# A change to a kernel

A Trainium2 kernel in raw Bass. Each change is traced through the code before it is run; then its result is given, and at the end why.

## The inputs

From the reference program:

~~~python
kernel_name = 'mk_xattn_ffn_d1_seqx_r4_8e2e26'
~~~

The reference program's inputs, by name, type and shape:

~~~text
x: float32 [4, 512, 256]
ctx_768: float32 [4, 512, 192]
L0_xattn_Wq: float32 [256, 256]
L0_xattn_bq: float32 [256]
L0_xattn_Wk: float32 [192, 256]
L0_xattn_bk: float32 [256]
L0_xattn_Wv: float32 [192, 256]
L0_xattn_bv: float32 [256]
L0_ffn_Wr: float32 [8, 256]
L0_ffn_W1: float32 [8, 1024, 256]
L0_ffn_b1: float32 [8, 1024]
L0_ffn_W2: float32 [8, 256, 1024]
L0_ffn_b2: float32 [8, 256]
~~~

## The kernel

This version passes the check below. Parts that the changes do not touch are left out, as marked.

~~~python
import math
from contextlib import ExitStack
import concourse.bass as bass
from concourse import mybir
F32 = mybir.dt.float32
F16 = mybir.dt.float16
BF16 = mybir.dt.bfloat16
I32 = mybir.dt.int32
ALU = mybir.AluOpType
ACT = mybir.ActivationFunctionType
AX = mybir.AxisListType
P = 128
B, LQ, D = 4, 512, 256
LK, TXT = 512, 192
E, M = 8, 1024
EPS = 1e-5
LEAST = -3e38
SCALE = float(D) ** -0.5
QT = LQ // P
KT = LK // P
NT = B * QT
DC = D // P
MC = M // P
TXT2 = TXT - P
FEAT = TXT + 1
PART = [P, FEAT - P]
N = NT * P
META = 4
ROW = D + META
TR = 2 * P
REGION = TR + N
UNITS = 2 * E
RING = 4
STAGE = list(range(RING + 1)) + [(u - RING - 1) % RING for u in range(RING + 1, UNITS)]
XBUF = 3
WARM2 = 5
MQ = MC // 4
EARLY = -(-(2 * (B - 1) * LQ - E * (TR - 1)) // TR)
BLOCKS = (2 * N - EARLY * TR + E * (P - 1)) // P
SINGLES = E - 1
PAIRS = (BLOCKS - SINGLES) // 2
LATE = PAIRS + SINGLES
SLOTS = EARLY + LATE
SEG = 2 * E
XB = 2
MB = 4
WARM = 14
def expert_tiles():
    pairs = list(range(EARLY + PAIRS))
    singles = list(range(EARLY + PAIRS, SLOTS))
    alone = EARLY + PAIRS - SINGLES - 1
    return pairs[:alone] + [s for both in zip(pairs[alone:-1], singles) for s in both] + pairs[-1:]
TILES = expert_tiles()
NTILES = len(TILES)
def is_pair(t):
    return TILES[t] < EARLY + PAIRS
def halves(t):
    return 2 if is_pair(t) else 1
def width(t):
    return P * halves(t)
def chunks(t):
    return MQ * 2 // halves(t)
def groups(t):
    return MC // chunks(t)
BEFORE = [sum(halves(k) for k in range(t)) for t in range(NTILES + 1)]
GROUPS = [sum(groups(k) for k in range(t)) for t in range(NTILES + 1)]
# ... lines 67 to 77 left out
            order += steps("logits", b - 1, 1)
# ... lines 79 to 89 left out
def build(nc, x, ctxT, WqT, bq, WkT, WvB, WrT, W1T, b1, W2T, b2, rows, out):
    uses = projection_order()
    with ExitStack() as ctx:
        def psum(name, shape, dt=F32):
            return ctx.enter_context(nc.psum_tensor(name, shape, dt))
        def sem(name):
            return ctx.enter_context(nc.semaphore(name))
        def sb(name, shape, dt=F32, scope=ctx):
            return scope.enter_context(nc.sbuf_tensor(name, shape, dt))
# ... lines 99 to 103 left out
        before = sb("before", [P, P], BF16)
# ... lines 105 to 114 left out
        slot_no = sb("slot_no", [P, EARLY])
# ... lines 116 to 119 left out
        expert_no = sb("expert_no", [P, E])
        seg_no = sb("seg_no", [P, SEG])
        none = sb("none", [P, SEG])
# ... lines 123 to 130 left out
        base = sb("base", [P, E])
        nextrow = sb("nextrow", [P, B + 1, E])
        expert_of = sb("expert_of", [P, SLOTS], I32)
        row_of = sb("row_of", [P, SLOTS], I32)
        rank_of = sb("rank_of", [P, SLOTS])
        again = sb("again", [P, SLOTS])
        have, whole, units, pairs = (sb(name, [P, E], I32) for name in ("have", "whole", "units", "pairs"))
        whole_f, last_whole, first_whole, left, took, rest, start_row, odd = (
            sb(name, [P, E]) for name in
            ("whole_f", "last_whole", "first_whole", "left", "took", "rest", "start_row", "odd"))
        lens, last_seg, first_seg, seg_row, seg_end = (
            sb(name, [P, SEG]) for name in ("lens", "last_seg", "first_seg", "seg_row", "seg_end"))
        pair_sum = sb("pair_sum", [P, 1])
        early_hot, early_row = (sb(name, [P, EARLY, E]) for name in ("early_hot", "early_row"))
        early_expert, early_at = (sb(name, [P, EARLY]) for name in ("early_expert", "early_at"))
        late_pos, late_seg, late_at, late_stop, late_offset, late_start, late_back, late_expert = (
            sb(name, [P, LATE]) for name in
# ... lines 148 to 172 left out
        staged = sa("staged", [P, RING, DC * M])
# ... lines 174 to 183 left out
        ctx_sb = [w[:, e, :].bitcast(F32).rearrange("p (c n) -> p c n", c=2) for w, e in ((w1h, E - 2), (w2l, E - 1))]
# ... lines 185 to 198 left out
        gh = sm("gh", [P, 2, MC, TR], F16)
# ... lines 200 to 213 left out
        ones_row = sem("ones_row")
# ... lines 215 to 227 left out
        stats2_ready = sem("stats2_ready")
# ... lines 229 to 231 left out
        ln2_var = sem("ln2_var")
        ln2_rstd = sem("ln2_rstd")
        xn2_ready = sem("xn2_ready")
        s_full = sem("s_full")
# ... lines 236 to 248 left out
        sent = [sem(f"sent{i}") for i in range(2)]
# ... lines 250 to 252 left out
        high_ready = sem("high_ready")
        low_ready = sem("low_ready")
        chain = sem("chain")
        tables_ready = sem("tables_ready")
# ... lines 257 to 266 left out
        g_high = sem("g_high")
# ... lines 268 to 283 left out
        def _(sp):
# ... lines 285 to 326 left out
            def load_rows(t):
                if t >= XB:
                    sp.wait_ge(h_full, GROUPS[t - XB + 1])
                if t >= MB:
                    sp.wait_ge(added, 16 * BEFORE[t - MB + 1])
                slot, wide = TILES[t], width(t)
                first = sp.value_load(row_of[0:1, slot:slot + 1], min_val=0, max_val=E * REGION - wide)
                sp.dma_start_transpose(xT[:, t % XB, :, 0:wide],
                                       rows[bass.ds(first, wide), 0:D].bitcast(F16)).then_inc(xt_in[t % XB], 16)
                sp.dma_start(xm[:, t % MB, 0:halves(t), :],
                             rows[bass.ds(first, wide), D:ROW].rearrange("(h p) d -> p h d", p=P)).then_inc(meta_in[t % MB], 16)
            sp.wait_ge(tables_ready, 1)
            sp.wait_ge(pads_set, 16 * E)
            sp.wait_ge(sent[0], 16 * QT * 4)
            sp.wait_ge(sent[1], 16 * QT * 2)
            load_rows(0)
            load_rows(1)
            sp.wait_ge(low_ready, UNITS)
            sp.dma_start(b2_sb[:], b2.partition_broadcast(P)).then_inc(b2_in, 16)
            for t in range(2, EARLY):
                load_rows(t)
            sp.wait_ge(tables_ready, 2)
            for i in range(2):
                sp.wait_ge(sent[i], 16 * QT * 4)
            for t in range(EARLY, NTILES):
                load_rows(t)
            sp.wait_ge(spare_set, 16)
            sp.wait_ge(stored, 16 * B)
            sp.wait_ge(added, 16 * BEFORE[NTILES])
        @block.gpsimd
        def _(pool):
# ... lines 358 to 371 left out
            exact = dict(allow_small_or_imprecise_dtypes=True)
            nc.gpsimd.iota(spare[:], pattern=[[P, 2]], base=N, channel_multiplier=1).then_inc(prep, 1)
            pool.wait_ge(prep, 4)
            nc.gpsimd.tensor_copy(send[0][:, 0:2, ROW - 1:ROW].bitcast(I32),
# ... lines 376 to 409 left out
            def send_rows(b, k, tiles=range(QT)):
                pool.wait_ge(gate_ready, b + 1)
                pool.wait_ge(row_split, 2 * (b + 1))
                for q in tiles:
                    pool.indirect_dma_start(out=rows, out_offset=bass.IndirectOffsetOnAxis(ap=place[:, b, k, q:q + 1], axis=0),
                                            in_=send[b % 2][:, q, :], in_offset=None).then_inc(sent[b % 2], 16)
# ... lines 416 to 438 left out
            def scatter(t):
                for r in range(halves(t)):
                    pool.wait_ge(y_ready, BEFORE[t] + r + 1)
                    if r == 0:
                        pool.wait_ge(added, 16 * (BEFORE[t] + r))
                    pool.indirect_dma_start(out=out, out_offset=bass.IndirectOffsetOnAxis(
                                                ap=xm[:, t % MB, r, META - 1:META].bitcast(I32), axis=0),
                                            in_=y2[:, t % 2, r, :], in_offset=None, compute_op=ALU.add).then_inc(added, 16)
            second_over_first(B - 1)
            pool.wait_ge(stored, 16 * (B - 1))
            pool.wait_ge(spare_set, 16)
            scatter(0)
            send_rows(B - 1, 0)
            send_rows(B - 1, 1)
            for t in range(1, EARLY):
                scatter(t)
            pool.wait_ge(stored, 16 * B)
            for t in range(EARLY, NTILES):
                scatter(t)
        @block.tensor
        def _(pe):
            pe.wait_ge(busy_set, 1)
            for k in range(WARM):
                nc.tensor.matmul(o_ps[0][:], busy[:, 0:P], busy[:], start=True, stop=True)
            def begin(use):
                n = uses[use]
                if n >= 2:
                    pe.wait_ge(proj_free[n % 2], n // 2)
                return proj[n % 2]
            def taken(use):
                pe.wait_ge(proj_free[uses[use] % 2], uses[use] // 2 + 1)
            def fold():
                pe.wait_ge(wqk_in, 32)
                for c in range(DC):
                    bank = begin(("a", 0, c))
# ... lines 474 to 538 left out
            def turn_normal(b):
                pe.wait_ge(xn2_ready, b + 1)
                turn_rows("x2t", b, xn2)
            def logits(b):
                pe.wait_ge(wr_in, 16)
                bank = begin(("logits", b, 0))
                taken(("x2t", b, 0))
                taken(("x2t", b, 1))
                for q in range(QT):
                    for c in range(DC):
                        i = nc.tensor.matmul(bank[:, q * E:(q + 1) * E], normT[:, c, q * P:(q + 1) * P],
                                             wr_sb[:, c, :], start=(c == 0), stop=(c == DC - 1))
                i.then_inc(proj_full, 1)
            def ranks(b):
                bank = begin(("rank", b, 0))
                pe.wait_ge(chosen_ready, b + 1)
                m = chosen[:].rearrange("p q e -> p (q e)")
                n = QT * E
                nc.tensor.matmul(bank[:, 0:n], before[:], m, start=True, stop=False, skip_group_check=True)
                for k in range(1, QT):
                    nc.tensor.matmul(bank[:, k * E:n], ones[:], m[:, 0:n - k * E], start=False, stop=False,
                                     skip_group_check=True)
                for k in range(QT):
                    i = nc.tensor.matmul(bank[:, n:n + E], ones[:], m[:, k * E:(k + 1) * E], start=False,
                                         stop=(k == QT - 1), skip_group_check=True)
                i.then_inc(proj_full, 1)
# ... lines 565 to 636 left out
            def second(t, e, r, m):
                n = BEFORE[t] + r
                if m == 0 and n >= 2:
                    pe.wait_ge(y_biased, n - 1)
                if r == 0 and m % chunks(t) == 0:
                    pe.wait_ge(gs_ready, split_of(t, m))
                parts = ((gh, w2h), (gh, w2l), (gl, w2h))
                for k, (l, w) in enumerate(parts):
# ... lines 645 to 649 left out
            def expert(t):
                slot = TILES[t]
                return pe.value_load(expert_of[0:1, slot:slot + 1], min_val=0, max_val=E - 1)
            pe.wait_ge(tables_ready, 1)
            now = expert(0)
            pe.wait_ge(low_ready, UNITS)
            for piece in range(2 * MC):
                hidden(0, now, piece)
            turn_normal(B - 1)
            logits(B - 1)
            for t in range(NTILES):
                then = None
                if t + 1 < NTILES:
                    if t + 1 == EARLY:
                        pe.wait_ge(tables_ready, 2)
                    then = expert(t + 1)
                    for piece in range(2 * MC):
                        hidden(t + 1, then, piece)
                for r in range(halves(t)):
                    for m in range(MC):
                        second(t, now, r, m)
                    if t == 0 and r == 0:
                        ranks(B - 1)
                now = then
        @block.scalar
        def _(act):
            act.dma_start(bq_sb[:], bq).then_inc(b_in, 16)
            act.dma_start(b1_sb[:], b1).then_inc(b_in, 16)
            def take(use, out_ap, in_ap, bias=None, scale=1.0):
                n = uses[use]
                if taken_by_vector(use):
                    return
                act.wait_ge(proj_full, n + 1)
                if bias is None:
                    nc.scalar.activation(out_ap, in_ap, ACT.Copy, scale=scale).then_inc(proj_free[n % 2], 1)
                else:
                    nc.scalar.activation(out_ap, in_ap, ACT.Identity, bias=bias, scale=scale).then_inc(proj_free[n % 2], 1)
            def soft(b, q):
                n = QT * b + q
                act.wait_ge(max_ready, n + 1)
                if n >= 2:
                    act.wait_ge(t_full, n - 1)
                nc.scalar.activation(probs[:, n % 2, :], s_ps[n % 2][:, 0:LK], ACT.Exp, bias=negmax[:, n:n + 1],
                                     accum_out=rowsum[:, n:n + 1]).then_inc(p_ready, 1)
# ... lines 694 to 718 left out
            def turned_rows(name, b):
                for c in range(DC):
                    take((name, b, c), normT[:, c, :], bank_of(name, b, c)[:])
# ... lines 722 to 727 left out
            def take_logits(b):
                take(("logits", b, 0), lg[:].rearrange("p a b -> p (a b)"), bank_of("logits", b, 0)[:, 0:QT * E])
# ... lines 730 to 786 left out
            nc.scalar.activation(warm[:, 1:2], warm[:, 0:1], ACT.Gelu).then_inc(warmed, 1)
            act.wait_ge(warmed, 1)
            act.wait_ge(tables_ready, 1)
            def gelus(t):
                slot = TILES[t]
                e = act.value_load(expert_of[0:1, slot:slot + 1], min_val=0, max_val=E - 1)
                for s in range(groups(t)):
                    group = GROUPS[t] + s
                    act.wait_ge(h_full, group + 1)
                    if t:
                        act.wait_ge(gs_ready, split_of(t - 1, (s + 1) * chunks(t) - 1))
                    for m in range(s * chunks(t), (s + 1) * chunks(t)):
                        at = (m % chunks(t)) * width(t)
                        i = nc.scalar.activation(g[:, m, 0:width(t)], h_ps[group % 4][:, at:at + width(t)], ACT.Gelu,
                                                 bias=b1_sb[:, bass.ds(e, 1), m:m + 1].rearrange("p a n -> p (a n)"),
                                                 scale=down[:, bass.ds(e * 2, 1), 0:1].rearrange("p a n -> p (a n)").bitcast(F32))
                    i.then_inc(g_ready, 1)
            for t in range(NTILES):
                if t == EARLY:
                    act.wait_ge(tables_ready, 2)
                gelus(t)
                if t == 0:
                    turned_rows("x2t", B - 1)
                    take_logits(B - 1)
        @block.vector
        def _(dve):
            links = [0]
            def link(ins):
                links[0] += 1
                ins.then_inc(chain, 1)
                dve.wait_ge(chain, links[0])
            def set_out():
                dve.wait_ge(b_in, 32)
                dve.wait_ge(consts, 1)
                link(nc.vector.tensor_tensor(b1q[:], b1_sb[:], b1_sb[:], ALU.mult))
                link(nc.vector.tensor_scalar(b1q[:], b1q[:], 4.0, None, ALU.mult))
                nc.vector.tensor_reduce(sq[:].rearrange("p (e k) c -> p e k c", k=2)[:, :, 0, 1], b1q[:], AX.X,
                                        ALU.add).then_inc(b1q_ready, 1)
                link(nc.vector.tensor_copy(nextrow[:, 0, :], base[:]))
            def query_bias():
                n = uses["qb", 0, 0]
                dve.wait_ge(proj_full, n + 1)
                nc.vector.tensor_scalar(qb_sb[:, 0:1], proj[n % 2][:, 0:1], SCALE, None, ALU.mult).then_inc(qb_ready, 1)
                nc.vector.tensor_scalar(qb_sb[0:PART[1], 1:2], proj[n % 2][0:PART[1], 1:2], SCALE, None,
                                        ALU.mult).then_inc(proj_free[n % 2], 1)
            def first_values(chunks):
                for k in chunks:
                    n = uses["v", 0, k]
                    dve.wait_ge(proj_full, n + 1)
                    nc.vector.tensor_copy(v_sb[:, k, :], proj[n % 2][:, 0:D]).then_inc(proj_free[n % 2], 1)
            def aggregate(which, b, ready, done):
                dve.wait_ge(ready, QT * (b + 1))
                for q in range(QT):
                    i = nc.vector.bn_aggr(mv[:, which, QT * b + q, :], stats[:, which, QT * b + q, :])
                link(i)
                tiles = slice(QT * b, QT * (b + 1))
                nc.vector.tensor_scalar(vare[:, which, tiles], mv[:, which, tiles, 1], EPS, None, ALU.add).then_inc(done, 1)
# ... lines 844 to 847 left out
            def ln1_moments(b):
                dve.wait_ge(x_in[b % XBUF], 16 * (b // XBUF + 1))
                for q in range(QT):
                    nc.vector.bn_stats(stats[:, 0, QT * b + q, :], x_sb[b % XBUF][:, q, :]).then_inc(stats1_ready, 1)
                aggregate(0, b, stats1_ready, ln_var)
            def ln1_apply(b):
                dve.wait_ge(ln_rstd, b + 1)
                if b:
                    dve.wait_ge(proj_full, uses["xt", b - 1, 1] + 1)
                for q in range(QT):
                    i = normal(0, b, q, xn[:, q, :], x_sb[b % XBUF][:, q, :])
                i.then_inc(xn_ready, 1)
            def ln2_apply(b):
                dve.wait_ge(ln2_rstd, b + 1)
                if b:
                    dve.wait_ge(proj_full, uses["x2t", b - 1, 1] + 1)
                    dve.wait_ge(row_split, 2 * b)
                for q in range(QT):
                    i = normal(1, b, q, xn2[:, q, :], x_sb[b % XBUF][:, q, :])
                i.then_inc(xn2_ready, 1)
            def row_max(b, q):
                n = QT * b + q
                dve.wait_ge(s_full, n + 1)
                nc.vector.tensor_reduce(negmax[:, n:n + 1], s_ps[n % 2][:, 0:LK], AX.X, ALU.max,
                                        negate=True).then_inc(max_ready, 1)
            def invert(b, q):
                n = QT * b + q
                dve.wait_ge(p_ready, n + 1)
                nc.vector.reciprocal(rowinv[:, n:n + 1], rowsum[:, n:n + 1]).then_inc(inv_ready, 1)
            def residual(b, q):
                n = QT * b + q
                dve.wait_ge(inv_ready, n + 1)
                dve.wait_ge(o_full, n + 1)
                nc.vector.scalar_tensor_tensor(out=x_sb[b % XBUF][:, q, :], in0=o_ps[n % 2][:, 0:D], scalar=rowinv[:, n:n + 1],
                                               in1=x_sb[b % XBUF][:, q, :], op0=ALU.mult, op1=ALU.add).then_inc(x2_ready, 1)
                dve.wait_ge(x2_ready, n + 1)
                nc.vector.bn_stats(stats[:, 1, n, :], x_sb[b % XBUF][:, q, :]).then_inc(stats2_ready, 1)
            def scale(e):
                n = uses["sum", e, 0]
                both = slice(2 * e, 2 * e + 2)
                sums = proj[n % 2][:, 0:4].rearrange("p (u c) -> p u c", c=2)
                dve.wait_ge(proj_full, n + 1)
                nc.vector.tensor_copy(total[:, both, :], sums).then_inc(proj_free[n % 2], 1)
                dve.wait_ge(proj_free[n % 2], n // 2 + 1)
                nc.vector.tensor_scalar(bound[:, both, 0], total[:, both, 0], 2.0, 2.0 ** -100, ALU.mult, ALU.max)
                link(nc.vector.scalar_tensor_tensor(out=bound[:, both, 1], in0=total[:, both, 0], scalar=4.0 * D,
                                                    in1=total[:, both, 1], op0=ALU.mult, op1=ALU.add))
                link(nc.vector.tensor_scalar(power[:, both, :], bound[:, both, :].bitcast(I32), 24, None, ALU.logical_shift_right))
                nc.vector.tensor_scalar(up[:, both, :], power[:, both, :], -2.0 ** 23, 205 * 2.0 ** 23, ALU.mult,
                                        ALU.add).then_inc(scale_ready, 1)
                link(nc.vector.tensor_scalar(down[:, both, :], power[:, both, :], 2.0 ** 23, 49 * 2.0 ** 23, ALU.mult, ALU.add))
            def low(u, parts=(0, 1)):
                dve.wait_ge(high_ready, u + 1)
                hi, lo = unit_tiles(u)
                for k in parts:
                    n = slice(k * M, (k + 1) * M)
                    i = nc.vector.scalar_tensor_tensor(out=lo[:, n], in0=stages[STAGE[u]][:, n], scalar=up[:, u, 0:1].bitcast(F32),
                                                       in1=hi[:, n], op0=ALU.mult, op1=ALU.subtract)
                if 1 in parts:
                    i.then_inc(low_ready, 1)
            def wide(a):
                return a.unsqueeze(2).to_broadcast([P, QT, E])
            def route_logits(b):
                n = uses["logits", b, 0]
                dve.wait_ge(proj_free[n % 2], n // 2 + 1)
                link(nc.vector.tensor_reduce(top[:], lg[:], AX.X, ALU.max))
                link(nc.vector.tensor_tensor(less_top[:], lg[:], wide(top[:]), ALU.subtract))
            def route_first(b):
                link(nc.vector.scalar_tensor_tensor(out=first_at[:], in0=less_top[:], scalar=0.0, in1=rank8[:],
                                                    op0=ALU.is_equal, op1=ALU.mult))
                link(nc.vector.tensor_reduce(first8[:], first_at[:], AX.X, ALU.max))
                link(nc.vector.tensor_tensor(first_one[:], rank8[:], wide(first8[:]), ALU.is_equal))
            def route_second(b):
                link(nc.vector.scalar_tensor_tensor(out=others[:], in0=first_one[:], scalar=LEAST,
                                                    in1=less_top[:], op0=ALU.mult, op1=ALU.add))
                nc.vector.tensor_reduce(gap[:], others[:], AX.X, ALU.max).then_inc(gap_ready, 1)
                dve.wait_ge(gap_ready, b + 1)
                link(nc.vector.tensor_tensor(second_at[:], others[:], wide(gap[:]), ALU.is_equal))
                link(nc.vector.tensor_tensor(second_at[:], second_at[:], rank8[:], ALU.mult))
                link(nc.vector.tensor_reduce(second8[:], second_at[:], AX.X, ALU.max))
                link(nc.vector.tensor_tensor(second_one[:], rank8[:], wide(second8[:]), ALU.is_equal))
                nc.vector.tensor_tensor(chosen[:], first_one[:], second_one[:], ALU.add).then_inc(chosen_ready, 1)
            def route_gates(b):
                if b >= 2:
                    dve.wait_ge(sent[b % 2], 32 * QT * (b // 2))
                if b == 0:
                    dve.wait_ge(pads_set, 16 * E)
                    dve.wait_ge(spare_set, 16)
                to = send[b % 2][:, :, D:ROW]
                nc.vector.tensor_copy(to[:, :, 2], first8[:])
                nc.vector.tensor_copy(to[:, :, 3].bitcast(I32), token[:, QT * b:QT * (b + 1)])
                dve.wait_ge(ratio_ready, b + 1)
                link(nc.vector.tensor_scalar(exp_sum[:], ratio[:], 1.0, None, ALU.add))
                link(nc.vector.reciprocal(exp_inv[:], exp_sum[:]))
                nc.vector.tensor_copy(to[:, :, 0], exp_inv[:])
                nc.vector.tensor_tensor(to[:, :, 1], ratio[:], exp_inv[:], ALU.mult)
            def route_places(b):
                n = uses["rank", b, 0]
                bank = proj[n % 2]
                dve.wait_ge(proj_full, n + 1)
                ahead = nextrow[:, b, :].unsqueeze(1).to_broadcast([P, QT, E])
                link(nc.vector.tensor_tensor(next_at[:], bank[:, 0:QT * E].rearrange("p (q e) -> p q e", e=E), ahead, ALU.add))
                nc.vector.tensor_tensor(nextrow[:, b + 1, :], bank[:, QT * E:QT * E + E], nextrow[:, b, :],
                                        ALU.add).then_inc(proj_free[n % 2], 1)
                nc.vector.tensor_tensor(place_of[:, 0], next_at[:], first_one[:], ALU.mult)
                link(nc.vector.tensor_tensor(place_of[:, 1], next_at[:], second_one[:], ALU.mult))
                link(nc.vector.tensor_reduce(place_sum[:], place_of[:], AX.X, ALU.add))
                nc.vector.tensor_copy(place[:, b, :, :], place_sum[:]).then_inc(gate_ready, 1)
            for k in range(2):
                nc.vector.memset(ctx_sb[k][TXT2:TXT2 + 1, 1, :], 1.0).then_inc(ones_row, 1)
            ln1_moments(0)
            ln1_apply(0)
# ... lines 960 to 1008 left out
                    aggregate(1, b, stats2_ready, ln2_var)
                    low(u + 2)
                    ln2_apply(b)
            def per_slot(a, n, k):
                return a.unsqueeze(2).to_broadcast([P, n, k])
            def per_part(a, n, k):
                return a.unsqueeze(1).to_broadcast([P, n, k])
            def early_table():
                link(nc.vector.tensor_tensor(have[:], nextrow[:, B - 1, :], base[:], ALU.subtract))
                link(nc.vector.tensor_scalar(whole[:], have[:], TR.bit_length() - 1, None, ALU.logical_shift_right))
                link(nc.vector.tensor_copy(whole_f[:], whole[:]))
                link(nc.vector.tensor_tensor_scan(last_whole[:], whole_f[:], none[:, 0:E], 0.0, ALU.add, ALU.add))
                link(nc.vector.tensor_tensor(first_whole[:], last_whole[:], whole_f[:], ALU.subtract))
                link(nc.vector.tensor_tensor(early_hot[:], per_slot(slot_no[:], EARLY, E), per_part(last_whole[:], EARLY, E), ALU.is_ge))
                link(nc.vector.tensor_reduce(early_expert[:], early_hot[:], AX.X, ALU.add))
                nc.vector.tensor_copy(expert_of[:, 0:EARLY], early_expert[:])
                nc.vector.tensor_scalar(rank_of[:, 0:EARLY], early_expert[:], -1.0, float(E), ALU.mult, ALU.add)
                link(nc.vector.scalar_tensor_tensor(out=start_row[:], in0=first_whole[:], scalar=-float(TR), in1=base[:],
                                                    op0=ALU.mult, op1=ALU.add))
                link(nc.vector.tensor_tensor(early_hot[:], per_slot(early_expert[:], EARLY, E), per_part(expert_no[:], EARLY, E), ALU.is_equal))
                link(nc.vector.tensor_tensor(early_row[:], early_hot[:], per_part(start_row[:], EARLY, E), ALU.mult))
                link(nc.vector.tensor_reduce(early_at[:], early_row[:], AX.X, ALU.add))
                nc.vector.tensor_tensor(row_of[:, 0:EARLY], early_at[:], slot_row[:], ALU.add).then_inc(tables_ready, 1)
                link(nc.vector.tensor_scalar(left[:], first_whole[:], -1.0, float(EARLY), ALU.mult, ALU.add))
                link(nc.vector.scalar_tensor_tensor(out=took[:], in0=left[:], scalar=0.0, in1=whole_f[:],
                                                    op0=ALU.max, op1=ALU.min))
                link(nc.vector.scalar_tensor_tensor(out=rest[:], in0=took[:], scalar=float(TR), in1=base[:],
                                                    op0=ALU.mult, op1=ALU.add))
            def late_table():
                end = nextrow[:, B, :]
                link(nc.vector.scalar_tensor_tensor(out=have[:], in0=end, scalar=float(P - 1), in1=rest[:],
                                                    op0=ALU.add, op1=ALU.subtract))
                nc.vector.tensor_scalar(units[:], have[:], P.bit_length() - 1, None, ALU.logical_shift_right)
                link(nc.vector.tensor_scalar(pairs[:], have[:], P.bit_length(), None, ALU.logical_shift_right))
                nc.vector.tensor_copy(odd[:], units[:])
                link(nc.vector.tensor_scalar(lens[:, 0:E], pairs[:], 2.0, None, ALU.mult))
                nc.vector.tensor_reduce(pair_sum[:], lens[:, 0:E], AX.X, ALU.add)
                link(nc.vector.tensor_tensor(lens[:, E:SEG], odd[:], lens[:, 0:E], ALU.subtract))
                nc.vector.tensor_scalar(pair_sum[:], pair_sum[:], 0.5, None, ALU.mult)
                link(nc.vector.tensor_tensor_scan(last_seg[:], lens[:], none[:], 0.0, ALU.add, ALU.add))
                link(nc.vector.tensor_tensor(first_seg[:], last_seg[:], lens[:], ALU.subtract))
                link(nc.vector.scalar_tensor_tensor(out=late_pos[:], in0=slot_min[:], scalar=pair_sum[:], in1=slot_add[:],
                                                    op0=ALU.min, op1=ALU.add))
                link(nc.vector.tensor_tensor(late_hot[:], per_slot(late_pos[:], LATE, SEG), per_part(last_seg[:], LATE, SEG), ALU.is_ge))
                nc.vector.tensor_tensor(odd[:], lens[:, 0:E], first_seg[:, E:SEG], ALU.subtract)
                nc.vector.scalar_tensor_tensor(out=seg_row[:, 0:E], in0=first_seg[:, 0:E], scalar=-float(P), in1=rest[:],
                                               op0=ALU.mult, op1=ALU.add)
                link(nc.vector.tensor_reduce(late_seg[:], late_hot[:], AX.X, ALU.add))
                nc.vector.scalar_tensor_tensor(out=seg_row[:, E:SEG], in0=odd[:], scalar=float(P), in1=rest[:],
                                               op0=ALU.mult, op1=ALU.add)
                link(nc.vector.tensor_scalar(late_seg[:], late_seg[:], float(SEG - 1), None, ALU.min))
                nc.vector.tensor_copy(seg_end[:].rearrange("p (k e) -> p k e", k=2), per_part(end, 2, E))
                link(nc.vector.tensor_tensor(late_hot[:], per_slot(late_seg[:], LATE, SEG), per_part(seg_no[:], LATE, SEG), ALU.is_equal))
                nc.vector.tensor_tensor(late_row[:], late_hot[:], per_part(seg_row[:], LATE, SEG), ALU.mult)
                link(nc.vector.tensor_tensor(late_end[:], late_hot[:], per_part(seg_end[:], LATE, SEG), ALU.mult))
                nc.vector.tensor_reduce(late_at[:], late_row[:], AX.X, ALU.add)
                link(nc.vector.tensor_reduce(late_stop[:], late_end[:], AX.X, ALU.add))
                nc.vector.scalar_tensor_tensor(out=late_offset[:], in0=late_pos[:], scalar=float(P), in1=late_at[:],
                                               op0=ALU.mult, op1=ALU.add)
                link(nc.vector.tensor_tensor(late_stop[:], late_stop[:], slot_wide[:], ALU.subtract))
                nc.vector.tensor_scalar(late_back[:], late_seg[:], float(E), -float(E), ALU.is_ge, ALU.mult)
                link(nc.vector.tensor_tensor(late_start[:], late_offset[:], late_stop[:], ALU.min))
                link(nc.vector.tensor_tensor(late_expert[:], late_seg[:], late_back[:], ALU.add))
                nc.vector.tensor_copy(expert_of[:, EARLY:SLOTS], late_expert[:])
                nc.vector.tensor_scalar(rank_of[:, EARLY:SLOTS], late_expert[:], -1.0, float(E), ALU.mult, ALU.add)
                nc.vector.tensor_tensor(again[:, EARLY:SLOTS], late_offset[:], late_start[:], ALU.subtract)
                nc.vector.tensor_copy(row_of[:, EARLY:SLOTS], late_start[:]).then_inc(tables_ready, 1)
            aggregate(1, B - 1, stats2_ready, ln2_var)
            early_table()
            low(UNITS - 2)
            low(UNITS - 1)
            for u in range(0, UNITS, 2):
                nc.vector.tensor_tensor(undo[:, u // 2:u // 2 + 1], down[:, u, 1:2].bitcast(F32),
                                        down[:, u + 1, 0:1].bitcast(F32), ALU.mult)
            dve.wait_ge(tables_ready, 1)
            def split(t, s, e):
                dve.wait_ge(g_ready, GROUPS[t] + s + 1)
                m, n = slice(s * chunks(t), (s + 1) * chunks(t)), slice(0, width(t))
                by = up[:, bass.ds(e * 2, 1), 1:2].rearrange("p a n -> p (a n)").bitcast(F32)
                nc.vector.tensor_scalar(gh[:, t % 2, m, n], g[:, m, n], by, None, ALU.mult).then_inc(g_high, 1)
                dve.wait_ge(g_high, GROUPS[t] + s + 1)
                nc.vector.scalar_tensor_tensor(out=gl[:, t % 2, m, n], in0=g[:, m, n], scalar=by, in1=gh[:, t % 2, m, n],
                                               op0=ALU.mult, op1=ALU.subtract).then_inc(gs_ready, 1)
            def gate(t):
                dve.wait_ge(meta_in[t % MB], metas_in(t))
# ... lines 1094 to 1101 left out
                nc.vector.scalar_tensor_tensor(out=gates[:, 3, n], in0=lane[:, n], scalar=again[:, slot:slot + 1],
                                               in1=gates[:, 2, n], op0=ALU.is_ge, op1=ALU.mult).then_inc(gated, 1)
            def result(t, r, e):
                dve.wait_ge(y_full, BEFORE[t] + r + 1)
                nc.vector.scalar_tensor_tensor(out=y1[:, r, :], in0=y_ps[(BEFORE[t] + r) % 2][:, 0:D], scalar=undo[:, bass.ds(e, 1)],
                                               in1=b2_sb[:, bass.ds(e, 1), :].rearrange("p a n -> p (a n)"),
                                               op0=ALU.mult, op1=ALU.add).then_inc(y_biased, 1)
                dve.wait_ge(y_biased, BEFORE[t] + r + 1)
                nc.vector.tensor_scalar(y2[:, t % 2, r, :], y1[:, r, :], gates[:, 3, r:r + 1], None,
                                        ALU.mult).then_inc(y_ready, 1)
            def results_begin(t):
                gate(t)
                if t >= 2:
                    dve.wait_ge(added, 16 * BEFORE[t - 1])
                dve.wait_ge(gated, t + 1)
            def expert(t):
                slot = TILES[t]
                return dve.value_load(expert_of[0:1, slot:slot + 1], min_val=0, max_val=E - 1)
            ln2_apply(B - 1)
            before = None
            now = expert(0)
            for s in range(groups(0)):
                split(0, s, now)
            dve.wait_ge(b2_in, 16)
            route_logits(B - 1)
            route_first(B - 1)
            route_second(B - 1)
            for t in range(NTILES):
                if t:
                    result(t - 1, halves(t - 1) - 1, before)
                then = None
                if t + 1 < NTILES:
                    if t + 1 == EARLY:
                        dve.wait_ge(tables_ready, 2)
                    then = expert(t + 1)
                    for s in range(groups(t + 1)):
                        split(t + 1, s, then)
                results_begin(t)
                if is_pair(t):
                    result(t, 0, now)
                if t == 1:
                    route_gates(B - 1)
                    route_places(B - 1)
                if t == 2:
                    late_table()
                before, now = now, then
            result(NTILES - 1, halves(NTILES - 1) - 1, before)
def kernel(x, ctx_768, L0_xattn_Wq, L0_xattn_bq, L0_xattn_Wk, L0_xattn_bk, L0_xattn_Wv, L0_xattn_bv,
# ... lines 1150 to 1170 left out
    args = [nc.dram_tensor(n, a.shape, mybir.dt.from_np(a.dtype), kind="ExternalInput").ap() for n, a in arrays.items()]
    out = nc.dram_tensor("out", (N + TR, D), F32, kind="ExternalOutput").ap()
    rows = nc.dram_tensor("rows", (E * REGION, ROW), F32).ap()
# ... lines 1174 to 1177 left out
~~~

## The check

Each version is built for the chip and then run in the instruction-level simulator with its race detector on. The run must end, and the outputs must be finite and agree with the reference within bounds. A version can fail by a data race, a semaphore race, a deadlock, NaN or inf, wrong values, a read of memory that it has not written, or a refusal by the build. The simulator fills memory that was never written with NaN and refuses most reads of bytes that still belong to an earlier tile.

## Change 1, to the kernel above

~~~diff
--- before.py
+++ after.py
@@ -35,21 +35,25 @@
 XBUF = 3
 WARM2 = 5
 MQ = MC // 4
-EARLY = -(-(2 * (B - 1) * LQ - E * (TR - 1)) // TR)
-BLOCKS = (2 * N - EARLY * TR + E * (P - 1)) // P
+FIRST_E = E - 1
+MINI = -(-((B - 2) * LQ - FIRST_E * (P - 1)) // P)
+EARLY = -(-(2 * (B - 1) * LQ - MINI * P - E * (TR - 1)) // TR)
+BLOCKS = (2 * N - MINI * P - EARLY * TR + E * (P - 1)) // P
 SINGLES = E - 1
 PAIRS = (BLOCKS - SINGLES) // 2
 LATE = PAIRS + SINGLES
-SLOTS = EARLY + LATE
+SLOTS = EARLY + LATE + MINI
+FIRST_LATE = MINI + EARLY
 SEG = 2 * E
 XB = 2
 MB = 4
 WARM = 14
 def expert_tiles():
     pairs = list(range(EARLY + PAIRS))
-    singles = list(range(EARLY + PAIRS, SLOTS))
+    singles = list(range(EARLY + PAIRS, EARLY + LATE))
     alone = EARLY + PAIRS - SINGLES - 1
-    return pairs[:alone] + [s for both in zip(pairs[alone:-1], singles) for s in both] + pairs[-1:]
+    first = list(range(EARLY + LATE, SLOTS))
+    return first + pairs[:alone] + [s for both in zip(pairs[alone:-1], singles) for s in both] + pairs[-1:]
 TILES = expert_tiles()
 NTILES = len(TILES)
 def is_pair(t):
@@ -141,6 +145,7 @@
         lens, last_seg, first_seg, seg_row, seg_end = (
             sb(name, [P, SEG]) for name in ("lens", "last_seg", "first_seg", "seg_row", "seg_end"))
         pair_sum = sb("pair_sum", [P, 1])
+        rest2 = sb("rest2", [P, E])
         early_hot, early_row = (sb(name, [P, EARLY, E]) for name in ("early_hot", "early_row"))
         early_expert, early_at = (sb(name, [P, EARLY]) for name in ("early_expert", "early_at"))
         late_pos, late_seg, late_at, late_stop, late_offset, late_start, late_back, late_expert = (
@@ -337,18 +342,21 @@
                              rows[bass.ds(first, wide), D:ROW].rearrange("(h p) d -> p h d", p=P)).then_inc(meta_in[t % MB], 16)
             sp.wait_ge(tables_ready, 1)
             sp.wait_ge(pads_set, 16 * E)
-            sp.wait_ge(sent[0], 16 * QT * 4)
-            sp.wait_ge(sent[1], 16 * QT * 2)
+            for i in range(2):
+                sp.wait_ge(sent[i], 16 * QT * 2)
+            sp.wait_ge(s_full, QT * B)
             load_rows(0)
             load_rows(1)
-            sp.wait_ge(low_ready, UNITS)
+            sp.wait_ge(low_ready, UNITS - 1)
             sp.dma_start(b2_sb[:], b2.partition_broadcast(P)).then_inc(b2_in, 16)
-            for t in range(2, EARLY):
+            sp.wait_ge(tables_ready, 2)
+            sp.wait_ge(sent[0], 16 * QT * 4)
+            for t in range(MINI, FIRST_LATE):
                 load_rows(t)
-            sp.wait_ge(tables_ready, 2)
+            sp.wait_ge(tables_ready, 3)
             for i in range(2):
                 sp.wait_ge(sent[i], 16 * QT * 4)
-            for t in range(EARLY, NTILES):
+            for t in range(FIRST_LATE, NTILES):
                 load_rows(t)
             sp.wait_ge(spare_set, 16)
             sp.wait_ge(stored, 16 * B)
@@ -450,10 +458,10 @@
             scatter(0)
             send_rows(B - 1, 0)
             send_rows(B - 1, 1)
-            for t in range(1, EARLY):
+            for t in range(1, FIRST_LATE):
                 scatter(t)
             pool.wait_ge(stored, 16 * B)
-            for t in range(EARLY, NTILES):
+            for t in range(FIRST_LATE, NTILES):
                 scatter(t)
         @block.tensor
         def _(pe):
@@ -652,24 +660,29 @@
                 return pe.value_load(expert_of[0:1, slot:slot + 1], min_val=0, max_val=E - 1)
             pe.wait_ge(tables_ready, 1)
             now = expert(0)
-            pe.wait_ge(low_ready, UNITS)
+            pe.wait_ge(low_ready, 2 * FIRST_E)
             for piece in range(2 * MC):
                 hidden(0, now, piece)
-            turn_normal(B - 1)
-            logits(B - 1)
             for t in range(NTILES):
                 then = None
+                if t == 1:
+                    logits(B - 1)
                 if t + 1 < NTILES:
-                    if t + 1 == EARLY:
+                    if t + 1 == MINI:
                         pe.wait_ge(tables_ready, 2)
+                        pe.wait_ge(low_ready, UNITS)
+                    if t + 1 == FIRST_LATE:
+                        pe.wait_ge(tables_ready, 3)
                     then = expert(t + 1)
                     for piece in range(2 * MC):
                         hidden(t + 1, then, piece)
                 for r in range(halves(t)):
                     for m in range(MC):
                         second(t, now, r, m)
-                    if t == 0 and r == 0:
-                        ranks(B - 1)
+                if t == 0:
+                    turn_normal(B - 1)
+                if t == MINI:
+                    ranks(B - 1)
                 now = then
         @block.scalar
         def _(act):
@@ -802,10 +815,12 @@
                                                  scale=down[:, bass.ds(e * 2, 1), 0:1].rearrange("p a n -> p (a n)").bitcast(F32))
                     i.then_inc(g_ready, 1)
             for t in range(NTILES):
-                if t == EARLY:
+                if t == MINI:
                     act.wait_ge(tables_ready, 2)
+                if t == FIRST_LATE:
+                    act.wait_ge(tables_ready, 3)
                 gelus(t)
-                if t == 0:
+                if t == 1:
                     turned_rows("x2t", B - 1)
                     take_logits(B - 1)
         @block.vector
@@ -953,68 +968,40 @@
                 link(nc.vector.tensor_tensor(place_of[:, 1], next_at[:], second_one[:], ALU.mult))
                 link(nc.vector.tensor_reduce(place_sum[:], place_of[:], AX.X, ALU.add))
                 nc.vector.tensor_copy(place[:, b, :, :], place_sum[:]).then_inc(gate_ready, 1)
-            for k in range(2):
-                nc.vector.memset(ctx_sb[k][TXT2:TXT2 + 1, 1, :], 1.0).then_inc(ones_row, 1)
-            ln1_moments(0)
-            ln1_apply(0)
-            query_bias()
-            first_values(range(0, 3))
-            set_out()
-            first_values(range(3, KT))
-            for b in range(B):
-                u = QT * b
-                last = b == B - 1
-                row_max(b, 0)
-                if not b:
-                    scale(0)
-                else:
-                    low(u - 1, (0,))
-                row_max(b, 1)
-                if b:
-                    scale(2 * b)
-                    low(u - 1, (1,))
-                row_max(b, 2)
-                if not last:
-                    ln1_moments(b + 1)
-                invert(b, 0)
-                if not last:
-                    ln1_apply(b + 1)
-                residual(b, 0)
-                row_max(b, 3)
-                if b:
-                    route_logits(b - 1)
-                    route_first(b - 1)
-                    route_second(b - 1)
-                if not last:
-                    low(u)
-                invert(b, 1)
-                residual(b, 1)
-                if not last:
-                    low(u + 1)
-                if b:
-                    route_gates(b - 1)
-                    route_places(b - 1)
-                if last:
-                    scale(2 * b + 1)
-                    low(u)
-                invert(b, 2)
-                residual(b, 2)
-                if not last:
-                    scale(2 * b + 1)
-                else:
-                    low(u + 1)
-                invert(b, 3)
-                residual(b, 3)
-                if not last:
-                    aggregate(1, b, stats2_ready, ln2_var)
-                    low(u + 2)
-                    ln2_apply(b)
             def per_slot(a, n, k):
                 return a.unsqueeze(2).to_broadcast([P, n, k])
             def per_part(a, n, k):
                 return a.unsqueeze(1).to_broadcast([P, n, k])
+            def first_table():
+                f = slice(0, FIRST_E)
+                slots = slice(EARLY + LATE, SLOTS)
+                n = slot_no[:, 0:MINI]
+                hot, at = early_hot[:, 0:MINI, f], early_row[:, 0:MINI, f]
+                link(nc.vector.tensor_tensor(have[:, f], nextrow[:, B - 2, f], base[:, f], ALU.subtract))
+                link(nc.vector.tensor_scalar(whole[:, f], have[:, f], P.bit_length() - 1, None, ALU.logical_shift_right))
+                link(nc.vector.tensor_copy(whole_f[:, f], whole[:, f]))
+                link(nc.vector.tensor_tensor_scan(last_whole[:, f], whole_f[:, f], none[:, f], 0.0, ALU.add, ALU.add))
+                link(nc.vector.tensor_tensor(first_whole[:, f], last_whole[:, f], whole_f[:, f], ALU.subtract))
+                link(nc.vector.tensor_tensor(hot, per_slot(n, MINI, FIRST_E), per_part(last_whole[:, f], MINI, FIRST_E), ALU.is_ge))
+                link(nc.vector.tensor_reduce(early_expert[:, 0:MINI], hot, AX.X, ALU.add))
+                nc.vector.tensor_copy(expert_of[:, slots], early_expert[:, 0:MINI])
+                nc.vector.tensor_scalar(rank_of[:, slots], early_expert[:, 0:MINI], -1.0, float(E), ALU.mult, ALU.add)
+                link(nc.vector.scalar_tensor_tensor(out=start_row[:, f], in0=first_whole[:, f], scalar=-float(P), in1=base[:, f],
+                                                    op0=ALU.mult, op1=ALU.add))
+                link(nc.vector.tensor_tensor(hot, per_slot(early_expert[:, 0:MINI], MINI, FIRST_E),
+                                             per_part(expert_no[:, f], MINI, FIRST_E), ALU.is_equal))
+                link(nc.vector.tensor_tensor(at, hot, per_part(start_row[:, f], MINI, FIRST_E), ALU.mult))
+                link(nc.vector.tensor_reduce(early_at[:, 0:MINI], at, AX.X, ALU.add))
+                nc.vector.scalar_tensor_tensor(out=row_of[:, slots], in0=n, scalar=float(P), in1=early_at[:, 0:MINI],
+                                               op0=ALU.mult, op1=ALU.add).then_inc(tables_ready, 1)
+                nc.vector.tensor_copy(rest2[:], base[:])
+                link(nc.vector.tensor_scalar(left[:, f], first_whole[:, f], -1.0, float(MINI), ALU.mult, ALU.add))
+                link(nc.vector.scalar_tensor_tensor(out=took[:, f], in0=left[:, f], scalar=0.0, in1=whole_f[:, f],
+                                                    op0=ALU.max, op1=ALU.min))
+                link(nc.vector.scalar_tensor_tensor(out=rest2[:, f], in0=took[:, f], scalar=float(P), in1=base[:, f],
+                                                    op0=ALU.mult, op1=ALU.add))
             def early_table():
-                link(nc.vector.tensor_tensor(have[:], nextrow[:, B - 1, :], base[:], ALU.subtract))
+                link(nc.vector.tensor_tensor(have[:], nextrow[:, B - 1, :], rest2[:], ALU.subtract))
                 link(nc.vector.tensor_scalar(whole[:], have[:], TR.bit_length() - 1, None, ALU.logical_shift_right))
                 link(nc.vector.tensor_copy(whole_f[:], whole[:]))
                 link(nc.vector.tensor_tensor_scan(last_whole[:], whole_f[:], none[:, 0:E], 0.0, ALU.add, ALU.add))
@@ -1023,7 +1010,7 @@
                 link(nc.vector.tensor_reduce(early_expert[:], early_hot[:], AX.X, ALU.add))
                 nc.vector.tensor_copy(expert_of[:, 0:EARLY], early_expert[:])
                 nc.vector.tensor_scalar(rank_of[:, 0:EARLY], early_expert[:], -1.0, float(E), ALU.mult, ALU.add)
-                link(nc.vector.scalar_tensor_tensor(out=start_row[:], in0=first_whole[:], scalar=-float(TR), in1=base[:],
+                link(nc.vector.scalar_tensor_tensor(out=start_row[:], in0=first_whole[:], scalar=-float(TR), in1=rest2[:],
                                                     op0=ALU.mult, op1=ALU.add))
                 link(nc.vector.tensor_tensor(early_hot[:], per_slot(early_expert[:], EARLY, E), per_part(expert_no[:], EARLY, E), ALU.is_equal))
                 link(nc.vector.tensor_tensor(early_row[:], early_hot[:], per_part(start_row[:], EARLY, E), ALU.mult))
@@ -1032,7 +1019,7 @@
                 link(nc.vector.tensor_scalar(left[:], first_whole[:], -1.0, float(EARLY), ALU.mult, ALU.add))
                 link(nc.vector.scalar_tensor_tensor(out=took[:], in0=left[:], scalar=0.0, in1=whole_f[:],
                                                     op0=ALU.max, op1=ALU.min))
-                link(nc.vector.scalar_tensor_tensor(out=rest[:], in0=took[:], scalar=float(TR), in1=base[:],
+                link(nc.vector.scalar_tensor_tensor(out=rest[:], in0=took[:], scalar=float(TR), in1=rest2[:],
                                                     op0=ALU.mult, op1=ALU.add))
             def late_table():
                 end = nextrow[:, B, :]
@@ -1069,18 +1056,74 @@
                 nc.vector.tensor_scalar(late_back[:], late_seg[:], float(E), -float(E), ALU.is_ge, ALU.mult)
                 link(nc.vector.tensor_tensor(late_start[:], late_offset[:], late_stop[:], ALU.min))
                 link(nc.vector.tensor_tensor(late_expert[:], late_seg[:], late_back[:], ALU.add))
-                nc.vector.tensor_copy(expert_of[:, EARLY:SLOTS], late_expert[:])
-                nc.vector.tensor_scalar(rank_of[:, EARLY:SLOTS], late_expert[:], -1.0, float(E), ALU.mult, ALU.add)
-                nc.vector.tensor_tensor(again[:, EARLY:SLOTS], late_offset[:], late_start[:], ALU.subtract)
-                nc.vector.tensor_copy(row_of[:, EARLY:SLOTS], late_start[:]).then_inc(tables_ready, 1)
+                nc.vector.tensor_copy(expert_of[:, EARLY:EARLY + LATE], late_expert[:])
+                nc.vector.tensor_scalar(rank_of[:, EARLY:EARLY + LATE], late_expert[:], -1.0, float(E), ALU.mult, ALU.add)
+                nc.vector.tensor_tensor(again[:, EARLY:EARLY + LATE], late_offset[:], late_start[:], ALU.subtract)
+                nc.vector.tensor_copy(row_of[:, EARLY:EARLY + LATE], late_start[:]).then_inc(tables_ready, 1)
+            for k in range(2):
+                nc.vector.memset(ctx_sb[k][TXT2:TXT2 + 1, 1, :], 1.0).then_inc(ones_row, 1)
+            ln1_moments(0)
+            ln1_apply(0)
+            query_bias()
+            first_values(range(0, 3))
+            set_out()
+            first_values(range(3, KT))
+            for b in range(B):
+                u = QT * b
+                last = b == B - 1
+                row_max(b, 0)
+                if not b:
+                    scale(0)
+                else:
+                    low(u - 1, (0,))
+                row_max(b, 1)
+                if b:
+                    scale(2 * b)
+                    low(u - 1, (1,))
+                row_max(b, 2)
+                if not last:
+                    ln1_moments(b + 1)
+                invert(b, 0)
+                if not last:
+                    ln1_apply(b + 1)
+                residual(b, 0)
+                row_max(b, 3)
+                if b:
+                    route_logits(b - 1)
+                    route_first(b - 1)
+                    route_second(b - 1)
+                if not last:
+                    low(u)
+                invert(b, 1)
+                residual(b, 1)
+                if not last:
+                    low(u + 1)
+                if b:
+                    route_gates(b - 1)
+                    route_places(b - 1)
+                if last:
+                    scale(2 * b + 1)
+                    low(u)
+                invert(b, 2)
+                residual(b, 2)
+                if not last:
+                    scale(2 * b + 1)
+                else:
+                    low(u + 1)
+                invert(b, 3)
+                residual(b, 3)
+                if not last:
+                    aggregate(1, b, stats2_ready, ln2_var)
+                    low(u + 2)
+                    ln2_apply(b)
+                if b == B - 2:
+                    first_table()
             aggregate(1, B - 1, stats2_ready, ln2_var)
-            early_table()
             low(UNITS - 2)
             low(UNITS - 1)
             for u in range(0, UNITS, 2):
                 nc.vector.tensor_tensor(undo[:, u // 2:u // 2 + 1], down[:, u, 1:2].bitcast(F32),
                                         down[:, u + 1, 0:1].bitcast(F32), ALU.mult)
-            dve.wait_ge(tables_ready, 1)
             def split(t, s, e):
                 dve.wait_ge(g_ready, GROUPS[t] + s + 1)
                 m, n = slice(s * chunks(t), (s + 1) * chunks(t)), slice(0, width(t))
@@ -1117,32 +1160,37 @@
             def expert(t):
                 slot = TILES[t]
                 return dve.value_load(expert_of[0:1, slot:slot + 1], min_val=0, max_val=E - 1)
-            ln2_apply(B - 1)
+            dve.wait_ge(tables_ready, 1)
             before = None
             now = expert(0)
-            for s in range(groups(0)):
-                split(0, s, now)
+            dve.wait_ge(low_ready, UNITS)
+            split(0, 0, now)
+            ln2_apply(B - 1)
+            split(0, 1, now)
+            early_table()
             dve.wait_ge(b2_in, 16)
-            route_logits(B - 1)
-            route_first(B - 1)
-            route_second(B - 1)
             for t in range(NTILES):
                 if t:
                     result(t - 1, halves(t - 1) - 1, before)
                 then = None
                 if t + 1 < NTILES:
-                    if t + 1 == EARLY:
+                    if t + 1 == MINI:
+                        route_logits(B - 1)
+                        route_first(B - 1)
+                        route_second(B - 1)
                         dve.wait_ge(tables_ready, 2)
+                    if t + 1 == FIRST_LATE:
+                        dve.wait_ge(tables_ready, 3)
                     then = expert(t + 1)
                     for s in range(groups(t + 1)):
                         split(t + 1, s, then)
                 results_begin(t)
                 if is_pair(t):
                     result(t, 0, now)
-                if t == 1:
+                if t == MINI:
                     route_gates(B - 1)
                     route_places(B - 1)
-                if t == 2:
+                if t == MINI + 1:
                     late_table()
                 before, now = now, then
             result(NTILES - 1, halves(NTILES - 1) - 1, before)
~~~

### Trace

1. The diff, hunk by hunk.
- Constants: new `FIRST_E`, `MINI`, `FIRST_LATE`; `EARLY`, `BLOCKS`, `SLOTS` and `TILES` altered.
- `rest2`: one new `[P, E]` float tensor.
- SP: waits on `sent`, `s_full`, `low_ready`, `tables_ready`; the loads fall into three phases.
- Pool: `scatter` loop bounds.
- PE: `low_ready` waits of 14 and then 16; `turn_normal`, `logits` and `ranks` move later.
- ACT: `tables_ready` 2 and 3; `turned_rows` and `take_logits` move to t == 1.
- DVE: new `first_table`; `early_table` from `rest2`; the main loop moves below the table definitions; the tail is reordered.

2. Constants. `MINI` = ceil((1024 − 889)/128) = 2. `EARLY` = ceil((3072 − 256 − 2040)/256) = 4 (it was 5). `BLOCKS` = 3832 // 128 = 29, `PAIRS` = 11, `LATE` = 18, `SLOTS` = 24, `FIRST_LATE` = 6. `TILES` = 22, 23, 0..6, then 7, 15, 8, 16, ..., 13, 21, 14: 24 entries. Slots 22 and 23 fail `TILES[t] < EARLY + PAIRS` (15), so tiles 0 and 1 are single: width 128, 4 chunks of 128 columns (512 fp32, one bank), 2 groups. `split(0, 0)` and `split(0, 1)` cover tile 0 exactly.

3. Are two whole blocks certain after two batches? A token picks two distinct experts, so at least one lies among the first seven: 1024 rows or more. Seven remainders of at most 127 leave 135 rows, hence two blocks. `first_table` sees `last_whole` of at least 2, so slots 0 and 1 count to an expert of at most 6. `took` sums to two blocks and `rest2` moves past them. The early guarantee is 3072 − 256 − 2040 = 776 rows, more than three tiles of 256, hence four. Late blocks: 2816 rows plus 1016 of rounding give at most 29 = 2·11 + 7. The arithmetic holds.

4. Is `nextrow[:, B - 2]` written when `first_table` reads it? At b = 2 the loop runs `route_places(1)`, which writes `nextrow[:, 2]`; later links precede the call. `early_table` reads `nextrow[:, 3]`, written by `route_places(2)` at b = 3, before the tail. Expert 7 of `rest2` comes from `tensor_copy(rest2[:], base[:])`; the partial overwrite follows two linked instructions. The Trainium skill warns that DVE program order does not make a read-after-write safe, and each dependent pair here is linked. `early_hot[:, 0:MINI, f]` and its operands are ordinary 3-D SBUF patterns.

5. DRAM rows. Mini loads need batches 0 and 1: `sent[0]` ≥ 128 and `sent[1]` ≥ 128. Can batch 2 fill `sent[0]` early? `route_gates(2)` waits `32 * QT * 1` = 128 before `gate_ready` 3 can come, so batch 2's sends start only after batch 0's all land. Batch 3 is held likewise on `sent[1]`. Batch 2 meanwhile scatters past `nextrow[:, 2]`, outside the two whole blocks. Early loads wait `sent[0]` ≥ 256 and stay below `nextrow[:, 3]`, which batch 3 does not touch.

6. Weights. PE starts at `low_ready` 14. `low` runs in unit order, so units 0..13 are ready; `undo` pairs units 2e and 2e+1, and FIRST_E = 7 covers experts 0..6. Tile 2 waits for 16. `scale(6)` and `scale(7)` come before `low(13)`, so ACT's `down` for tile 0 is ordered through `h_full`.

7. Buffers shared with attention. `low(13)` comes after `residual(3, 2)` but before `residual(3, 3)`. Could PSUM be overwritten early? PE executes its matmuls in order; if `y_ps` shares `o_ps`, the first `second(0)` waits `gs_ready`, which DVE raises after the last residual. In SBUF, `STAGE[14]` = 1 and `STAGE[15]` = 2 are still live at 14. `b2_sb` waits 15; `gh` and `gl` wait 16 through DVE. `xT` and `xm` wait `s_full` 16. Where `g`, `xT`, `xm` and `h_ps` lie is left out, so no printed overlap exists.

8. First trips, for a deadlock. DVE: `split(0, 0)` needs `g_ready` 1, from `gelus(0)`, from `hidden(0)`, from `load_rows(0)` and `low_ready` 14. All precede DVE's wait or lie on other engines. Then `ln2_apply(3)`, `split(0, 1)`, `early_table` (`tables_ready` 2), `split(1, ·)`. One question is whether ACT or another engine waits for `xn2_ready` 4 before `gelus(0)`: `split_rows` is left out, so its engine and place do not show. The printed ACT tail has only `tables_ready` 1 before the gelus.

9. The routing of batch 3. PE: `hidden(1)`, `second(0)`, `turn_normal(3)`, then `logits(3)` at t = 1. ACT: `gelus(1)`, `turned_rows`, `take_logits`, then `gelus(2)`. `gelus(1)` needs `hidden(1)` and tile 0's splits only. DVE: `split(1)`, `result(0, 0)`, `route_logits(3)`, `route_second(3)`, `split(2)`. No cycle. Projection order is still x2t, logits, rank, so `uses` agrees with the issue order.

10. Middle trip t = 2. PE runs `hidden(3)`, `second(2, 0)`, `second(2, 1)`, `ranks(3)`. `second(2, 1)` has n = 3 and needs `y_biased` 2, given by `result(1, 0)`. DVE does `results_begin(2)` on `added` ≥ 16 (`scatter(0)`), `result(2, 0)`, then waits on `ranks`. Pool sends batch 3 only after `scatter(0)`, and `scatter(1)` follows the sends; DVE first needs `added` 32 at t = 3, after `gate_ready` 4. SP: `load_rows(4)` needs `added` 16 and `load_rows(5)` 32. The ring closes without a cycle.

11. Last trips. `late_table` at t = 3 uses `nextrow[:, 4]` from t = 2; `tables_ready` 3 is awaited at t + 1 = 6 on DVE and PE, at t = 6 on ACT, and by SP before `load_rows(6)`, together with both `sent` at 256. The late ranges are slots 4..21, disjoint from 22 and 23. The final result is tile 23, slot 14, a pair.

12. New read: `again[:, slot:slot + 1]` for slots 22 and 23. `first_table` writes `expert_of`, `rank_of` and `row_of`, not `again`; `late_table` writes only slots 4..21. Early slots 0..3 are not written in printed code either, so an initial fill exists in left-out lines. Whether it covers the whole tensor or only `0:EARLY` does not show; a narrow fill would give a read of unwritten memory at tile 0's gate.

13. Reused routing buffers. `lg` and `chosen` of batch 2 are consumed in b = 3 before `low(13)`; ACT and PE pass through `low_ready` 14, which orders ACT's later overwrite of `lg`, and DVE's own `proj_full` wait in `route_places(2)` orders its later overwrite of `chosen`, although `tables_ready` 1 now comes earlier. `scatter(0)` still waits `stored` for three batches, and mini tokens come from batches 0 and 1.

14. Weighing. No printed line yields a cycle, a race or a wrong count. The riskiest new access is tile 0's early start beside live staging, closed as far as printed by `sp.wait_ge(s_full, QT * B)`, `low_ready` 15 for `b2_sb` and `dve.wait_ge(low_ready, UNITS)` for the splits. The residual risks are the fill of `again`, the placement of `g`, and the engine of `split_rows`, all unseen. The forecast is a pass.

Verdict before the run: it passes the check (chance of passing: 66 in 100).

### Result

The version passed the check. It also gave the right result on a Trainium2 chip.

## Why change 1 passed

A near version failed with a data race:

~~~text
RaceCondition: Single-core race (core 0)
WRITE(gh) without proper synchronization with prior op READ(staged) which is DVE instruction #329, but this WRITE is only synchronized with DVE instructions through #325.
Prior Instruction I-10731 : DVE TensorScalarPtr wait:S[high_ready]>=16 out=[dt.float16@w2l_set+14336:[[16384, 128], [1, 1024]]] in=[dt.float32@staged_set+4096:[[8192, 128], [1, 1024]], dt.float32@up_set+30:[[32, 128], [1, 1]], dt.float16@w2h_set+14336:[[16384, 128], [1, 1024]]] op0=AluOpType.mult reverse0=False op1=AluOpType.subtract reverse1=False apply_transpose=False is_tensor_scalar_addr=False is_scalar_tensor_tensor=True is_tensor_tensor_scan=False negate_second_output=False 
[cut]
~~~

From that version to this one:

~~~diff
--- before.py
+++ after.py
@@ -1164,4 +1164,5 @@
             before = None
             now = expert(0)
+            dve.wait_ge(low_ready, UNITS)
             split(0, 0, now)
             ln2_apply(B - 1)
~~~

The easiest place to break is the first write of `gh`. The near version's message pairs `WRITE(gh)` with `READ(staged)`, so `gh` lies over bytes of the staging ring. The read uses `staged_set+4096`, `up_set+30` and `w2l_set+14336`: stage 2, unit 15, expert 7. It is the first half of `low(UNITS - 1)`, since `STAGE[15]` is 2.

Before change 1 the order came round through the engines. `pe.wait_ge(low_ready, UNITS)` held `hidden(0)`, hence `g_ready` and the first split, until all 16 units were done. Change 1 lowers that wait to `2 * FIRST_E`, which is 14, so `g_ready` no longer implies units 14 and 15. The message agrees: the write is synchronised with DVE only through #325, and the read is #329.

The one differing line, `dve.wait_ge(low_ready, UNITS)` before `split(0, 0, now)`, restores the order. `low` raises `low_ready` on its second half, so 16 means that both reads of unit 15 have finished. The rule comes from the message: program order on DVE does not by itself count as synchronisation for this write after read. The Trainium skill makes the like warning only for a read after a write. The passing version also gave the right result on a chip; the near version is not run there.

The trace in hindsight. The forecast was right. Step 7 decided it: it finds stages 1 and 2 "still live at 14" and that `gh` and `gl` "wait 16 through DVE", and step 14 names the wait. That `gh` overlaps `staged` was not printed until the message.

Step 8 is false in "has only `tables_ready` 1 before the gelus": the printed tail also has `act.wait_ge(warmed, 1)`, met by the activation just before it. No conclusion changes.

Step 9's projection order and the open doubts of steps 7, 8 and 12 rest on left-out lines. In the simulator, the pass settles that `again` is written for slots 22 and 23, that no cycle runs through `split_rows`, and that the places of `g`, `xT`, `xm` and `h_ps` raise no race.

To carry over. When a change lowers another engine's semaphore wait so that work starts earlier, check which buffer reuse that wait also ordered; here DVE's own write over a staging buffer it had read needed its own wait on `low_ready`.
